# A change to a kernel

A Trainium2 kernel in Tile for eight cores. Each change is traced through the code before it is run; then its result is given, and at the end why.

## The inputs

From the reference program:

~~~python
kernel_name = 'mk_xattn_ffn_d1_seqx_r2_380688'
~~~

The reference program's inputs, by name, type and shape, before any split over the cores:

~~~text
x: bfloat16 [8, 512, 1024]
ctx_512: bfloat16 [8, 512, 256]
L0_ffn_select_weight: bfloat16 [8, 1024, 8]
L0_ffn_select_mean_diff: bfloat16 [8, 1024]
L0_ffn_imp_center: bfloat16 [8]
L0_ffn_imp_slope: bfloat16 [8]
L0_ffn_lora_update: bfloat16 [8, 1024, 8]
L0_ffn_lora_degen: bfloat16 [8, 1024, 8]
L0_ffn_bias_w: bfloat16 [8, 1024]
L0_ffn_debias_w: bfloat16 [8, 1024]
~~~

## The kernel

This version passes the check below.

~~~python
from contextlib import ExitStack
import concourse.bass as bass
from concourse import mybir
from concourse.kernels.custom_comms.operand import get_peer_info
from concourse.libnrt import ArmIdentity
BF = mybir.dt.bfloat16
F32 = mybir.dt.float32
ALU = mybir.AluOpType
ACTF = mybir.ActivationFunctionType
AX = mybir.AxisListType
ET = mybir.EngineType
E = 1024
EPS = 1e-5
SCALE = 1.0 / (32.0 ** 0.5)
KMAX2 = (75.0 / (32.0 * SCALE)) ** 2
CHUNKS = [(0, 1), (128, 1), (256, 1), (384, 1)]
def input_shard_spec():
    s = (("core_a", "core_b", "hbm"), None, None)
    return {"x": s, "ctx_512": s}
def chip(arm):
    base = int(arm) - int(arm) % 8
    by_rank = {a.logical % 8: a.pa for a in (ArmIdentity(base + j, n=512) for j in range(8))}
    return [by_rank[r] for r in range(8)]
def kernel(tc, ins, outs):
    nc = tc.nc
    x, ctx = ins["x"], ins["ctx_512"]
    out = outs[0]
    st = ExitStack()
    const = st.enter_context(tc.sbuf_pool(name="const", bufs=1))
    work = st.enter_context(tc.sbuf_pool(name="work", bufs=3))
    fx = st.enter_context(tc.sbuf_pool(name="fx", bufs=2))
    ptp = st.enter_context(tc.sbuf_pool(name="ptp", bufs=8))
    ps_s = st.enter_context(tc.psum_pool(name="ps_s", bufs=3))
    ps_o = st.enter_context(tc.psum_pool(name="ps_o", bufs=1))
    ps_m = st.enter_context(tc.psum_pool(name="ps_m", bufs=1))
    x_all = const.tile([128, 4, E], BF, name="x_all")
    x_sb = [x_all[:, i, :] for i in range(4)]
    c_sb = const.tile([128, 4, 256], BF, name="c_sb")
    nc.sync.dma_start(out=x_sb[0][:, 0:512], in_=x[0, 0:128, 0:512])
    nc.scalar.dma_start(out=c_sb[:], in_=ctx[0].rearrange("(p c) e -> p c e", p=128))
    nc.sync.dma_start(out=x_sb[0][:, 512:1024], in_=x[0, 0:128, 512:1024])
    for qc in range(1, 4):
        nc.sync.dma_start(out=x_sb[qc], in_=x[0, qc * 128:(qc + 1) * 128, :])
    w_raw = const.tile([128, 8, 4, 16], BF, name="w_raw")
    u_raw = const.tile([128, 8, 4, 16], BF, name="u_raw")
    g_raw = const.tile([128, 8, 4, 16], BF, name="g_raw")
    mdb = const.tile([24, E], BF, name="mdb")
    dgT = const.tile([72, E], BF, name="dgT")
    nc.sync.dma_start(out=mdb[0:8, :], in_=ins["L0_ffn_select_mean_diff"][:, :])
    nc.sync.dma_start(out=mdb[8:16, :], in_=ins["L0_ffn_debias_w"][:, :])
    nc.sync.dma_start(out=mdb[16:24, :], in_=ins["L0_ffn_bias_w"][:, :])
    for t_, nm in ((w_raw, "L0_ffn_select_weight"), (u_raw, "L0_ffn_lora_update"), (g_raw, "L0_ffn_lora_degen")):
        nc.sync.dma_start(out=t_[:].rearrange("p n j r -> p (n j) r"),
                          in_=ins[nm].ap().rearrange("n (j p b) s -> p (n j) (b s)", j=4, b=2))
    cen_b = const.tile([128, 8], BF, name="cen_b")
    slp_b = const.tile([128, 8], BF, name="slp_b")
    nc.sync.dma_start(out=cen_b[:], in_=ins["L0_ffn_imp_center"].ap().rearrange("(o n) -> o n", o=1).broadcast_to([128, 8]))
    nc.sync.dma_start(out=slp_b[:], in_=ins["L0_ffn_imp_slope"].ap().rearrange("(o n) -> o n", o=1).broadcast_to([128, 8]))
    xres = []
    for ci, (t0, s) in enumerate(CHUNKS):
        if s == 1:
            xres.append(x_sb[ci])
            continue
        n, fs = 128 // s, E // s
        xr = const.tile([128, fs], BF, name=f"xr{ci}")
        for i in range(s):
            nc.sync.dma_start(out=xr[i * n:(i + 1) * n, :], in_=x[0, t0:t0 + n, i * fs:(i + 1) * fs])
        xres.append(xr)
    ident = const.tile([128, 128], BF, name="ident")
    nc.gpsimd.memset(ident[:], 1.0)
    nc.gpsimd.affine_select(out=ident[:], in_=ident[:], compare_op=ALU.is_equal, fill=0.0, base=0,
                            pattern=[[-1, 128]], channel_multiplier=1)
    mhalf = const.tile([128, 1], F32, name="mhalf")
    nc.gpsimd.memset(mhalf[:], -0.5)
    zed = const.tile([128, 256], BF, name="zed")
    nc.vector.memset(zed[:], 0.0)
    kT = const.tile([128, 2, 4, 128], BF, name="kT")
    v_sb = const.tile([128, 4, 8, 33], BF, name="v_sb")
    nc.gpsimd.memset(v_sb[:], 1.0)
    qT = [const.tile([128, 8, 128], BF, name=f"qT{i}") for i in range(4)]
    def rstd(ve):
        rs = work.tile([128, 1], F32, tag="rs", name="rs")
        nc.gpsimd.tensor_tensor(out=rs[:], in0=ve[:], in1=mhalf[:], op=ALU.pow)
        return rs
    def prep_q(c):
        stt = work.tile([128, 2, 6], F32, tag="bst", name="bst")
        for hf in range(2):
            nc.vector.bn_stats(out=stt[:, hf, :], in_=x_sb[c][:, hf * 512:(hf + 1) * 512])
            if c and not hf:
                yield
        mv = work.tile([128, 2], F32, tag="mv", name="mv")
        nc.vector.bn_aggr(out=mv[:], in_=stt[:])
        ve = work.tile([128, 1], F32, tag="ve", name="ve")
        nc.vector.tensor_scalar_add(ve[:], mv[:, 1:2], EPS)
        rs = rstd(ve)
        yield
        q = [None, None]
        def norm(half):
            q[half] = work.tile([128, 4, 4, 32], BF, tag=f"q{half}", name="q")
            nc.vector.tensor_scalar(
                out=q[half][:].rearrange("p g v d -> p v g d"),
                in0=x_sb[c][:, half * 512:(half + 1) * 512].rearrange("p (v g d) -> p v g d", v=4, g=4),
                scalar1=mv[:, 0:1], scalar2=rs[:, 0:1], op0=ALU.subtract, op1=ALU.mult)
        def trans(half):
            pq = ps_m.tile([128, 4, 128], BF, tag="m", name="pq")
            for g in range(4):
                nc.tensor.transpose(pq[:, g, :], q[half][:, g].rearrange("p v d -> p (v d)"), ident[:])
            nc.vector.tensor_copy(qT[c][:, half * 4:half * 4 + 4, :], pq[:])
        norm(0)
        if c == 0:
            yield
        norm(1)
        yield
        trans(0)
        yield
        trans(1)
        yield
    pk = [ps_s.tile([128, 4, 128], BF, tag="s", name=f"pk{i}") for i in range(2)]
    pw = ps_s.tile([128, 256], F32, tag="s", name="pw")
    def warm(k):
        for _ in range(k):
            nc.tensor.matmul(pw[:], lhsT=zed[:, 0:128], rhs=zed[:], start=True, stop=True)
    def prep_k(half):
        for t in range(4):
            nc.tensor.transpose(pk[half][:, t, :], c_sb[:, t, half * 128:(half + 1) * 128], ident[:])
    def copy_k(half, copy):
        copy(kT[:, half], pk[half][:])
    blk4 = const.tile([128, 4], BF, name="blk4")
    ones1 = const.tile([128, 1], BF, name="ones1")
    nc.vector.memset(ones1[:], 1.0)
    ksq = [const.tile([128, 4, 128], BF, name=f"ksq{i}") for i in range(2)]
    unsafe = const.tile([1, 1], mybir.dt.int32, name="unsafe")
    def k_norms():
        nrm = ps_s.tile([128, 2, 4, 4], F32, tag="s", name="nrm")
        for half in range(2):
            for t in range(4):
                nc.tensor.matmul(nrm[:, half, t, :], lhsT=ksq[half][:, t, :], rhs=blk4[:], start=True, stop=True)
        big = work.tile([128, 32], BF, tag="big", name="big")
        nc.vector.tensor_scalar(out=big[:], in0=nrm[:].rearrange("p a b c -> p (a b c)"), scalar1=KMAX2, scalar2=None,
                                op0=ALU.is_gt)
        yield
        cnt = ps_s.tile([1, 32], F32, tag="s", name="cnt")
        nc.tensor.matmul(cnt[:], lhsT=ones1[:], rhs=big[:], start=True, stop=True)
        nc.vector.tensor_reduce(out=unsafe[:], in_=cnt[:], axis=AX.X, op=ALU.max)
        yield
    def exact_attention():
        with tc.For_i(0, 4) as c:
            def xs(c0, w):
                return x_all[:, bass.ds(c, 1), bass.ds(c0, w)].rearrange("p o f -> p (o f)")
            stt = fx.tile([128, 2, 6], F32, tag="bst", name="bst")
            for hf in range(2):
                nc.vector.bn_stats(out=stt[:, hf, :], in_=xs(hf * 512, 512))
            mv = fx.tile([128, 2], F32, tag="mv", name="mv")
            nc.vector.bn_aggr(out=mv[:], in_=stt[:])
            ve = fx.tile([128, 1], F32, tag="ve", name="ve")
            nc.vector.tensor_scalar_add(ve[:], mv[:, 1:2], EPS)
            rs = fx.tile([128, 1], F32, tag="rs", name="rs")
            nc.gpsimd.tensor_tensor(out=rs[:], in0=ve[:], in1=mhalf[:], op=ALU.pow)
            qx = fx.tile([128, 2, 4, 128], BF, tag="qx", name="qx")
            for half in range(2):
                q = fx.tile([128, 4, 4, 32], BF, tag="q", name="q")
                nc.vector.tensor_scalar(
                    out=q[:].rearrange("p g v d -> p v g d"),
                    in0=xs(half * 512, 512).rearrange("p (v g d) -> p v g d", v=4, g=4),
                    scalar1=mv[:, 0:1], scalar2=rs[:, 0:1], op0=ALU.subtract, op1=ALU.mult)
                pq = ps_m.tile([128, 4, 128], BF, tag="m", name="pq")
                for g in range(4):
                    nc.tensor.transpose(pq[:, g, :], q[:, g].rearrange("p v d -> p (v d)"), ident[:])
                nc.vector.tensor_copy(qx[:, half], pq[:])
            with tc.For_i(0, 2) as half:
                ks = fx.tile([128, 512], BF, tag="ks", name="ks")
                nc.vector.tensor_copy(ks[:], kT[:, bass.ds(half, 1)].rearrange("p o c k -> p (o c k)"))
                vs = fx.tile([128, 4, 4, 33], BF, tag="vs", name="vs")
                nc.vector.tensor_copy(vs[:], v_sb[:, :, bass.ds(half * 4, 4), :])
                with tc.For_i(0, 4) as g:
                    qs = fx.tile([128, 128], BF, tag="qs", name="qs")
                    nc.vector.tensor_copy(qs[:], qx[:, bass.ds(half, 1), bass.ds(g, 1)].rearrange("p a b k -> p (a b k)"))
                    for kvl in range(4):
                        b = kvl * 32
                        sx = ps_s.tile([128, 512], F32, tag="s", name="sx")
                        nc.tensor.matmul(sx[:], lhsT=qs[b:b + 32, :], rhs=ks[b:b + 32, :],
                                         start=True, stop=True, tile_position=(b, 0))
                        nm = fx.tile([128, 1], F32, tag="nm", name="nm")
                        nc.vector.tensor_reduce(out=nm[:], in_=sx[:], axis=AX.X, op=ALU.max)
                        nc.vector.tensor_scalar(out=nm[:], in0=nm[:], scalar1=-SCALE, scalar2=None, op0=ALU.mult)
                        px = fx.tile([128, 4, 128], BF, tag="px", name="px")
                        nc.scalar.activation(out=px[:].rearrange("p c k -> p (c k)"), in_=sx[:], func=ACTF.Exp,
                                             scale=SCALE, bias=nm[:, 0:1])
                        pp = ps_m.tile([128, 4, 128], BF, tag="m", name="pp")
                        for t in range(4):
                            nc.tensor.transpose(pp[:, t, :], px[:, t, :], ident[:])
                        pxT = fx.tile([128, 4, 128], BF, tag="pxT", name="pxT")
                        nc.vector.tensor_copy(pxT[:], pp[:])
                        ox = ps_o.tile([128, 33], F32, tag="o", name="ox")
                        for t in range(4):
                            nc.tensor.matmul(ox[:], lhsT=pxT[:, t, :],
                                             rhs=vs[:, t, kvl, :],
                                             start=(t == 0), stop=(t == 3))
                        rx = fx.tile([128, 1], F32, tag="rx", name="rx")
                        nc.vector.reciprocal(rx[:], ox[:, 32:33])
                        xc = xs(half * 512 + g * 32 + kvl * 128, 32)
                        nc.vector.scalar_tensor_tensor(out=xc, in0=ox[:, 0:32], scalar=rx[:, 0:1], in1=xc,
                                                       op0=ALU.mult, op1=ALU.add)
        nc.vector.memset(kT[:], 0.0)
        nc.vector.memset(v_sb[:, :, :, 0:32], 0.0)
    wall = const.tile([128, 8, 8, 17], BF, name="wall")
    crow = const.tile([2, 136], BF, name="crow")
    ones2 = const.tile([2, 128], BF, name="ones2")
    nc.vector.memset(ones2[:], 1.0)
    cen_s = const.tile([128, 8], F32, name="cen_s")
    blk = {}
    def prep_ffn():
        nc.gpsimd.tensor_tensor(out=cen_s[:], in0=cen_b[:], in1=slp_b[:], op=ALU.mult)
        nc.gpsimd.tensor_copy(wall[:, :, :, 0:8].rearrange("p k n s -> p n k s"),
                              w_raw[:].rearrange("p n j (b s) -> p n (j b) s", b=2))
        yield
        pm = ps_m.tile([128, 8, 24], BF, tag="m", name="pm")
        mv_ = mdb[:].rearrange("n (j p b) -> n j b p", j=4, b=2)
        for kb in range(8):
            nc.tensor.transpose(pm[:, kb, :], mv_[:, kb // 2, kb % 2, :], ident[0:24, 0:24])
        mdT = const.tile([128, 8, 24], BF, name="mdT")
        nc.vector.tensor_copy(mdT[:], pm[:])
        yield
        nc.gpsimd.tensor_scalar(out=wall[:, :, :, 8], in0=mdT[:, :, 0:8], scalar1=-2.0, scalar2=None, op0=ALU.mult)
        nc.gpsimd.tensor_copy(wall[:, :, :, 9:17].rearrange("p k n s -> p n k s"),
                              u_raw[:].rearrange("p n j (b s) -> p n (j b) s", b=2))
        msk = const.tile([16, 8, 17], F32, name="msk")
        nc.gpsimd.memset(msk[:], -1.0)
        nc.gpsimd.memset(msk[:, :, 8:9], -0.5)
        nc.gpsimd.affine_select(out=msk[:, :, 0:9], in_=msk[:, :, 0:9], compare_op=ALU.is_equal, fill=0.0, base=0,
                                pattern=[[-1, 8], [0, 9]], channel_multiplier=1)
        nc.gpsimd.affine_select(out=msk[:, :, 9:17], in_=msk[:, :, 9:17], compare_op=ALU.is_equal, fill=0.0, base=-8,
                                pattern=[[-1, 8], [0, 8]], channel_multiplier=1)
        ones16 = const.tile([16, 2], F32, name="ones16")
        nc.gpsimd.memset(ones16[:], 1.0)
        yield
        gal = const.tile([128, 8, 8, 9], BF, name="gal")
        nc.gpsimd.tensor_copy(gal[:, :, :, 0:8].rearrange("p k n h -> p n k h"),
                              g_raw[:].rearrange("p n j (b h) -> p n (j b) h", b=2))
        nc.gpsimd.tensor_copy(gal[:, :, :, 8], mdT[:, :, 16:24])
        yield
        pc = ps_m.tile([16, 8, 17], F32, tag="m", name="pc")
        for kb in range(8):
            nc.tensor.matmul(pc[:].rearrange("p n s -> p (n s)"), lhsT=mdT[:, kb, 0:16],
                             rhs=wall[:, kb].rearrange("p n s -> p (n s)"), start=(kb == 0), stop=(kb == 7))
        cm = const.tile([16, 8, 17], F32, name="cm")
        nc.vector.tensor_tensor(out=cm[:], in0=pc[:], in1=msk[:], op=ALU.mult)
        yield
        pb = ps_m.tile([2, 136], F32, tag="m", name="pb")
        nc.tensor.matmul(pb[:], lhsT=ones16[:], rhs=cm[:].rearrange("p n s -> p (n s)"), start=True, stop=True)
        chi = const.tile([2, 136], BF, name="chi")
        nc.vector.tensor_copy(chi[:], pb[:])
        nc.vector.scalar_tensor_tensor(out=crow[:], in0=chi[:], scalar=selrow[:, 0:1], in1=pb[:],
                                       op0=ALU.mult, op1=ALU.add)
        yield
        for hf in range(2):
            pd = ps_m.tile([72, 4, 128], BF, tag="m", name="pd")
            for kk in range(4):
                nc.tensor.transpose(pd[:, kk, :], gal[:, hf * 4 + kk].rearrange("p n h -> p (n h)"), ident[:])
            nc.vector.tensor_copy(dgT[:, hf * 512:hf * 512 + 512].rearrange("h (j p b) -> h j b p", j=2, b=2),
                                  pd[:].rearrange("h (j b) p -> h j b p", b=2))
            yield
    prio = const.tile([128, 8], F32, name="prio")
    nc.gpsimd.iota(prio[:], pattern=[[-1, 8]], base=8, channel_multiplier=0, allow_small_or_imprecise_dtypes=True)
    selrow = const.tile([2, 1], F32, name="selrow")
    nc.gpsimd.iota(selrow[:], pattern=[[0, 1]], base=0, channel_multiplier=-1, allow_small_or_imprecise_dtypes=True)
    NCH = len(CHUNKS)
    za = [const.tile([128, 8, 9], F32, name=f"za{ci}") for ci in range(NCH)]
    for ci in range(NCH):
        nc.vector.memset(za[ci][:, :, 8:9], 1.0)
    x2 = [const.tile([128, E // s], F32, name=f"x2_{ci}") for ci, (t0, s) in enumerate(CHUNKS)]
    PIECES = [[(0, E)]] * (NCH - 1) + [[(c0, 256) for c0 in range(0, E, 256)]]
    gat = [[const.tile([128, 8, w], BF, name=f"gat{ci}_{c0}") for c0, w in PIECES[ci]] for ci in range(NCH)]
    bst2 = [const.tile([128, 4 // s, 6], F32, name=f"bst2_{ci}") for ci, (t0, s) in enumerate(CHUNKS)]
    class Round:
        def __init__(self, ci, half, gp, left):
            self.ci, self.half, self.gp, self.left, self.po = ci, half, gp, left, None
    def groups():
        for ci, (t0, s) in enumerate(CHUNKS):
            if s == 1:
                for half in range(2):
                    for gp in range(2):
                        r = Round(ci, half, gp, 2)
                        for gi in range(2):
                            yield ci, r, half, gp * 2 + gi, 1
            else:
                for gp in range(2):
                    r = Round(ci, 0, gp, 2)
                    for half in range(2):
                        yield ci, r, half, gp * 2, 2
    def qk_exp(u):
        ci, r, half, g0, ng = u
        t0, s = CHUNKS[ci]
        n = 128 // s
        qc, off = t0 // 128, t0 % 128
        sc = [ps_s.tile([128, 2, 4, ng, n], F32, tag="s", name="sc") for _ in range(2)]
        for t in range(4):
            for kvl in range(4):
                b = kvl * 32
                nc.tensor.matmul(sc[kvl // 2][:, kvl % 2, t], lhsT=kT[b:b + 32, half, t, :],
                                 rhs=qT[qc][b:b + 32, half * 4 + g0:half * 4 + g0 + ng, off:off + n],
                                 start=True, stop=True, tile_position=(b, 0))
        pts = []
        while pre:
            pre.pop(0)()
        for i in range(2):
            pt = ptp.tile([128, 2, 4, ng, n], BF, tag="pt", name="pt")
            nc.scalar.activation(out=pt[:].rearrange("p a b c d -> p (a b c d)"),
                                 in_=sc[i][:].rearrange("p a b c d -> p (a b c d)"), func=ACTF.Exp, scale=SCALE)
            pts.append(pt)
        return pts
    def pv(u, pts):
        ci, r, half, g0, ng = u
        t0, s = CHUNKS[ci]
        n = 128 // s
        if r.po is None:
            r.po = ps_o.tile([128, 8, 33], F32, tag="o", name="po")
        part = half if s == 2 else 0
        for kvl in range(4):
            if kvl == 2:
                yield None
            for gi in range(ng):
                slot = kvl * 2 + (g0 + gi) % 2
                for t in range(4):
                    nc.tensor.matmul(r.po[part * n:part * n + n, slot, :], lhsT=pts[kvl // 2][:, kvl % 2, t, gi, :],
                                     rhs=v_sb[:, t, half * 4 + kvl, :], start=(t == 0), stop=(t == 3),
                                     tile_position=(0, part * n))
        r.left -= 1
        if r.left:
            yield None
            return
        rc = work.tile([128, 8], F32, tag="rc", name="rc")
        nc.vector.reciprocal(rc[:], r.po[:, :, 32])
        on = work.tile([128, 8, 32], F32, tag="on", name="on")
        nc.vector.tensor_tensor(out=on[:], in0=r.po[:, :, 0:32],
                                in1=rc[:].unsqueeze(2).broadcast_to([128, 8, 32]), op=ALU.mult)
        def fv(ap):
            hb = r.half * 512
            return ap[:, hb:hb + 512].rearrange("p (k g d) -> p k g d", k=4, g=2)[:, :, r.gp, :]
        eng = nc.vector if ci == len(CHUNKS) - 1 else nc.gpsimd
        eng.tensor_tensor(out=fv(x2[ci]), in0=fv(xres[ci]), in1=on[:].rearrange("p (k g) d -> p k (g d)", g=2),
                          op=ALU.add)
        def stats():
            nc.vector.bn_stats(out=bst2[ci][:, r.half * 2 + r.gp, :], in_=fv(x2[ci]))
        yield stats
    tail = [False]
    pre = []
    def pst(shape, dt, name):
        if tail[0]:
            return ps_s.tile(shape, dt, tag="s", name=name)
        return ps_m.tile(shape, dt, tag="m", name=name)
    def ffn(ci, cc):
        t0, s = CHUNKS[ci]
        n, fs, nb = 128 // s, E // s, 8 // s
        mv = work.tile([128, 2], F32, tag="mv2", name="mv2")
        nc.vector.bn_aggr(out=mv[:], in_=bst2[ci][:])
        ve = work.tile([128, 1], F32, tag="ve2", name="ve2")
        if s == 1:
            mean = mv[:, 0:1]
            nc.vector.tensor_scalar_add(ve[:], mv[:, 1:2], EPS)
        else:
            nc.vector.scalar_tensor_tensor(out=mv[:, 1:2], in0=mv[:, 0:1], scalar=mv[:, 0:1], in1=mv[:, 1:2],
                                           op0=ALU.mult, op1=ALU.add)
            yield
            pmv = pst([128, 2], F32, "pmv")
            nc.tensor.matmul(pmv[:], lhsT=blk[s][:], rhs=mv[:], start=True, stop=True)
            mvc = work.tile([128, 2], F32, tag="mvc", name="mvc")
            nc.vector.tensor_copy(mvc[:], pmv[:])
            mean = mvc[:, 0:1]
            nc.vector.scalar_tensor_tensor(out=ve[:], in0=mvc[:, 0:1], scalar=mvc[:, 0:1], in1=mvc[:, 1:2],
                                           op0=ALU.mult, op1=ALU.subtract)
            nc.vector.tensor_scalar(out=ve[:], in0=ve[:], scalar1=-1.0, scalar2=EPS, op0=ALU.mult, op1=ALU.add)
        rs = rstd(ve)
        hh = work.tile([128, 1], F32, tag="hh", name="hh")
        nc.vector.reciprocal(hh[:], ve[:])
        nc.vector.tensor_scalar(out=hh[:], in0=hh[:], scalar1=-E * EPS, scalar2=float(E), op0=ALU.mult, op1=ALU.add)
        yield
        h = work.tile([128, fs], BF, tag="h", name="h")
        nc.vector.tensor_scalar(out=h[:], in0=x2[ci][:], scalar1=mean, scalar2=rs[:, 0:1],
                                op0=ALU.subtract, op1=ALU.mult)
        yield
        hv = h[:].rearrange("t (j p b) -> t j b p", p=128, b=2)
        hT = work.tile([128, nb, 128], BF, tag="hT", name="hT")
        for l0 in range(0, nb, 4):
            ph = pst([128, 4, 128], BF, "ph")
            for lb in range(l0, l0 + 4):
                nc.tensor.transpose(ph[:, lb - l0, :], hv[:, lb // 2, lb % 2, :], ident[:])
            nc.vector.tensor_copy(hT[:, l0:l0 + 4], ph[:])
            yield
        pr = pst([128, 8, 17], F32, "pr")
        for i in range(s):
            nc.tensor.matmul(pr[i * n:i * n + n].rearrange("p n s -> p (n s)"), lhsT=ones2[:, 0:n], rhs=crow[:],
                             start=True, stop=False, tile_position=(0, i * n))
        for kb in range(8):
            src, lb = kb // nb, kb % nb
            for i in range(s):
                nc.tensor.matmul(pr[i * n:i * n + n].rearrange("p n s -> p (n s)"),
                                 lhsT=hT[:, lb, src * n:src * n + n],
                                 rhs=wall[:, kb].rearrange("p n s -> p (n s)"), start=False, stop=(kb == 7),
                                 tile_position=(0, i * n))
            if kb == 3:
                yield
        df = work.tile([128, 8, 8], F32, tag="df", name="df")
        nc.vector.tensor_copy(df[:], pr[:, :, 0:8])
        den = work.tile([128, 8], F32, tag="den", name="den")
        nc.vector.tensor_scalar_add(den[:], pr[:, :, 8], hh[:, 0:1])
        nc.vector.tensor_copy(za[ci][:, :, 0:8], pr[:, :, 9:17])
        nc.vector.tensor_tensor(out=df[:], in0=df[:], in1=df[:], op=ALU.mult)
        nc.vector.reciprocal(den[:], den[:])
        num = work.tile([128, 8], F32, tag="num", name="num")
        nc.vector.tensor_reduce(out=num[:], in_=df[:], axis=AX.X, op=ALU.add)
        nc.vector.tensor_tensor(out=den[:], in0=den[:], in1=slp_b[:], op=ALU.mult)
        nc.vector.tensor_tensor(out=num[:], in0=num[:], in1=den[:], op=ALU.mult)
        nc.vector.tensor_tensor(out=num[:], in0=num[:], in1=cen_s[:], op=ALU.subtract)
        ez = work.tile([128, 8], F32, tag="ez", name="ez")
        def expz():
            nc.scalar.activation(out=ez[:], in_=num[:], func=ACTF.Exp, scale=-1.0)
        yield
        if tail[0]:
            expz()
        else:
            pre.append(expz)
        yield
        dd = work.tile([128, 8], F32, tag="dd", name="dd")
        nc.vector.tensor_scalar_add(dd[:], ez[:], 1.0)
        dm = work.tile([128, 1], F32, tag="dm", name="dm")
        nc.vector.tensor_reduce(out=dm[:], in_=dd[:], axis=AX.X, op=ALU.min)
        oh = work.tile([128, 8], F32, tag="oh", name="oh")
        nc.vector.scalar_tensor_tensor(out=oh[:], in0=dd[:], scalar=dm[:, 0:1], in1=prio[:],
                                       op0=ALU.is_equal, op1=ALU.mult)
        gm = work.tile([128, 1], F32, tag="gm", name="gm")
        nc.vector.reciprocal(gm[:], dm[:])
        cm = work.tile([128, 1], F32, tag="cm", name="cm")
        nc.vector.tensor_reduce(out=cm[:], in_=oh[:], axis=AX.X, op=ALU.max)
        om = work.tile([128, 1], F32, tag="om", name="om")
        nc.gpsimd.tensor_scalar(out=om[:], in0=gm[:], scalar1=-1.0, scalar2=1.0, op0=ALU.mult, op1=ALU.add)
        dg = work.tile([128, 128], BF, tag="dg", name="dg")
        nc.gpsimd.tensor_scalar(out=dg[:], in0=ident[:], scalar1=om[:, 0:1], scalar2=None, op0=ALU.mult)
        nc.vector.tensor_scalar(out=oh[:], in0=oh[:], scalar1=cm[:, 0:1], scalar2=gm[:, 0:1],
                                op0=ALU.is_equal, op1=ALU.mult)
        z = work.tile([128, 72], BF, tag="z", name="z")
        nc.vector.tensor_tensor(out=z[:].rearrange("p (n s) -> p n s", s=9), in0=za[ci][:],
                                in1=oh[:].unsqueeze(2).broadcast_to([128, 8, 9]), op=ALU.mult)
        yield
        pz = pst([72, n], BF, "pz")
        nc.tensor.transpose(pz[:], z[0:n, :], ident[0:n, 0:n])
        zT = work.tile([72, n], BF, tag="zT", name="zT")
        nc.vector.tensor_copy(zT[:], pz[:])
        yield
        for pi, (c0, w) in enumerate(PIECES[ci]):
            y = gat[ci][pi]
            for c1 in range(0, w, 256):
                cs = c0 + c1
                pf = pst([128, 256], F32, "pf")
                nc.tensor.matmul(pf[:], lhsT=zT[:], rhs=dgT[:, cs:cs + 256], start=True, stop=False)
                nc.tensor.matmul(pf[:], lhsT=dg[:], rhs=h[:, cs:cs + 256], start=False, stop=True)
                nc.vector.tensor_tensor(out=y[:, 0, c1:c1 + 256], in0=pf[:], in1=x2[ci][:, cs:cs + 256], op=ALU.add)
                if c1 + 256 < w:
                    yield
            sem = cc.sems[ci + pi]
            for arm in tc.SwitchCoreId([ET.Pool], n=256):
                rank = arm.logical % 8
                pas = chip(arm)
                if rank == 0:
                    cc.wait_entry_barrier(synchronizes=[y[:, 1:8, :]])
                    cc.wait_inc(sem, sum(get_peer_info(pas[r], pas[0]).peer_dma_mask.bit_count()
                                         for r in range(1, 8)), acquire=[y[:, 1:8, :]])
                else:
                    p = get_peer_info(arm.pa, pas[0])
                    cc.remote_dma(y[:, rank, :], y[:, 0, :], remote_sem=sem, pid=p.peer_pid,
                                  routing_id=p.peer_routing_id, dma_engine_mask=p.peer_dma_mask)
            for arm in tc.SwitchCoreId([ET.SP], n=256):
                if arm.logical % 8 == 0:
                    nc.sync.dma_start(out=out[:, t0:t0 + n, c0:c0 + w].rearrange("r t f -> t r f"), in_=y[:])
            yield
    with tc.collective(replica_groups=[list(range(8))], shared_outs=[g[:, 1:8, :] for gs in gat for g in gs],
                       sems=sum(len(p) for p in PIECES)) as cc:
        A, B, C = 0, 1, 2
        sched = {}
        def plan(gen, k0, *when):
            for dk, slot in when:
                sched.setdefault((k0 + dk, slot), []).append(gen)
        def run(k, slot):
            for gen in sched.pop((k, slot), []):
                next(gen, None)
        man = tc.manual_schedule(engines={ET.PE, ET.Activation, ET.DVE, ET.Pool})
        man.__enter__()
        pq0 = prep_q(0)
        next(pq0)
        nc.vector.tensor_reduce(out=blk4[:], in_=ident[:].rearrange("p (k d) -> p k d", d=32), axis=AX.X, op=ALU.max)
        warm(6)
        prep_k(0)
        prep_k(1)
        for hf in range(2):
            nc.scalar.activation(out=ksq[hf][:], in_=pk[hf][:], func=ACTF.Square)
        copy_k(1, nc.scalar.copy)
        copy_k(0, nc.vector.tensor_copy)
        nc.gpsimd.tensor_copy(v_sb[:, :, :, 0:32], c_sb[:].rearrange("p c (k d) -> p c k d", d=32))
        kn = k_norms()
        next(pq0)
        next(kn)
        next(pq0)
        next(kn)
        next(pq0)
        flag = nc.values_load(unsafe[0:1, 0:1], min_val=0, max_val=128)
        with tc.If(flag > 0, preferred_fallthrough_block=False):
            exact_attention()
        plan(pq0, 1, (0, A))
        plan(prep_q(1), 0, (1, C), (2, A), (3, A), (4, A), (5, A))
        plan(prep_ffn(), 0, (0, B), (0, C), (1, B), (2, C), (6, C), (7, C), (8, A), (8, C))
        for c in (2, 3):
            plan(prep_q(c), 8 * c - 7, (1, A), (1, B), (3, B), (5, A), (5, C))
        us = list(groups())
        D = 2
        pts = []
        last = {}
        for k, u in enumerate(us):
            last[u[0]] = k
        todo = []
        for k in range(len(us) + D):
            if k < len(us):
                pts.append(qk_exp(us[k]))
            else:
                tail[0] = True
            pvg = pv(us[k - D], pts[k - D]) if k >= D else None
            run(k, A)
            if pvg:
                next(pvg)
            for g_ in todo:
                g_()
            run(k, B)
            f = next(pvg) if pvg else None
            todo = [f] if f else []
            run(k, C)
            if k >= D:
                ci = us[k - D][0]
                if last[ci] == k - D:
                    plan(ffn(ci, cc), k, (1, C), (2, A), (2, C), (3, A), (3, C), (4, A), (4, C), (5, C), (6, B),
                         (6, C), (7, A), (7, C), (8, A), (8, B))
            if k == len(us) - 1:
                man.__exit__(None, None, None)
        for g_ in todo:
            g_()
        for key in sorted(sched):
            run(*key)
    st.close()
~~~

## The check

Each version is built for the chip and then run in the instruction-level simulator with its race detector on. The run must end, and the outputs must be finite and agree with the reference within bounds. A version can fail by a data race, a semaphore race, a deadlock, NaN or inf, wrong values, a read of memory that it has not written, or a refusal by the build. The simulator fills memory that was never written with NaN and refuses most reads of bytes that still belong to an earlier tile. Tile gives a tile its slot at its first write; tiles of one tag take their slots in the order in which the code first writes them, while other ready work may be reordered; a deadlock over slots is found when the kernel is built. The race detector takes semaphore waits and drains, with what follows from them, as order. Queue order serves between TensorE's matmuls and transposes, except in the row-tile case below; on another engine it does not order a compute instruction's write after an earlier compute instruction's read, whatever the distance. It also counts as data races, when nothing orders them, two engines on one PSUM bank and 32-partition quadrant, reads included; two matmuls from different row tiles of one tiling mode into one bank and quadrant; and two Pool instructions in which different Q7 cores both read or both write the same 16 partitions, the cores being counted from each operand's start partition. A wait on an engine's compute instruction covers its earlier compute instructions. Most reads of SBUF or PSUM bytes last written under another tensor's name are refused, padding included.

## Change 1, to the kernel above

~~~diff
--- before.py
+++ after.py
@@ -83,6 +83,7 @@
         nc.gpsimd.tensor_tensor(out=rs[:], in0=ve[:], in1=mhalf[:], op=ALU.pow)
         return rs
     def prep_q(c):
+        neng = nc.gpsimd if c > 1 else nc.vector
         stt = work.tile([128, 2, 6], F32, tag="bst", name="bst")
         for hf in range(2):
             nc.vector.bn_stats(out=stt[:, hf, :], in_=x_sb[c][:, hf * 512:(hf + 1) * 512])
@@ -97,7 +98,7 @@
         q = [None, None]
         def norm(half):
             q[half] = work.tile([128, 4, 4, 32], BF, tag=f"q{half}", name="q")
-            nc.vector.tensor_scalar(
+            neng.tensor_scalar(
                 out=q[half][:].rearrange("p g v d -> p v g d"),
                 in0=x_sb[c][:, half * 512:(half + 1) * 512].rearrange("p (v g d) -> p v g d", v=4, g=4),
                 scalar1=mv[:, 0:1], scalar2=rs[:, 0:1], op0=ALU.subtract, op1=ALU.mult)
@@ -243,6 +244,8 @@
         for kb in range(8):
             nc.tensor.matmul(pc[:].rearrange("p n s -> p (n s)"), lhsT=mdT[:, kb, 0:16],
                              rhs=wall[:, kb].rearrange("p n s -> p (n s)"), start=(kb == 0), stop=(kb == 7))
+            if kb == 3:
+                yield
         cm = const.tile([16, 8, 17], F32, name="cm")
         nc.vector.tensor_tensor(out=cm[:], in0=pc[:], in1=msk[:], op=ALU.mult)
         yield
@@ -337,12 +340,17 @@
         def fv(ap):
             hb = r.half * 512
             return ap[:, hb:hb + 512].rearrange("p (k g d) -> p k g d", k=4, g=2)[:, :, r.gp, :]
-        eng = nc.vector if ci == len(CHUNKS) - 1 else nc.gpsimd
+        closing = r.half == 1 and r.gp == 1
+        eng = nc.vector if closing or ci == len(CHUNKS) - 1 else nc.gpsimd
         eng.tensor_tensor(out=fv(x2[ci]), in0=fv(xres[ci]), in1=on[:].rearrange("p (k g) d -> p k (g d)", g=2),
                           op=ALU.add)
         def stats():
             nc.vector.bn_stats(out=bst2[ci][:, r.half * 2 + r.gp, :], in_=fv(x2[ci]))
-        yield stats
+        if eng is nc.vector:
+            stats()
+            yield None
+        else:
+            yield stats
     tail = [False]
     pre = []
     def pst(shape, dt, name):
@@ -381,12 +389,14 @@
         yield
         hv = h[:].rearrange("t (j p b) -> t j b p", p=128, b=2)
         hT = work.tile([128, nb, 128], BF, tag="hT", name="hT")
-        for l0 in range(0, nb, 4):
-            ph = pst([128, 4, 128], BF, "ph")
+        ph = pst([128, 8, 128], BF, "ph")
+        for l0 in range(0, 8, 4):
             for lb in range(l0, l0 + 4):
-                nc.tensor.transpose(ph[:, lb - l0, :], hv[:, lb // 2, lb % 2, :], ident[:])
-            nc.vector.tensor_copy(hT[:, l0:l0 + 4], ph[:])
-            yield
+                nc.tensor.transpose(ph[:, lb, :], hv[:, lb // 2, lb % 2, :], ident[:])
+            if not tail[0] and l0 == 0:
+                yield
+            nc.vector.tensor_copy(hT[:, l0:l0 + 4], ph[:, l0:l0 + 4])
+        yield
         pr = pst([128, 8, 17], F32, "pr")
         for i in range(s):
             nc.tensor.matmul(pr[i * n:i * n + n].rearrange("p n s -> p (n s)"), lhsT=ones2[:, 0:n], rhs=crow[:],
@@ -505,25 +515,20 @@
         flag = nc.values_load(unsafe[0:1, 0:1], min_val=0, max_val=128)
         with tc.If(flag > 0, preferred_fallthrough_block=False):
             exact_attention()
-        plan(pq0, 1, (0, A))
-        plan(prep_q(1), 0, (1, C), (2, A), (3, A), (4, A), (5, A))
-        plan(prep_ffn(), 0, (0, B), (0, C), (1, B), (2, C), (6, C), (7, C), (8, A), (8, C))
+        plan(pq0, 1, (0, C))
+        plan(prep_q(1), 0, (1, C), (2, B), (3, B), (4, C), (6, C))
+        plan(prep_ffn(), 0, (0, B), (2, C), (3, B), (4, B), (5, B), (5, C), (7, B), (7, C), (8, B))
         for c in (2, 3):
-            plan(prep_q(c), 8 * c - 7, (1, A), (1, B), (3, B), (5, A), (5, C))
+            plan(prep_q(c), 8 * (c - 1), (0, B), (3, C), (4, C), (6, C), (10, B))
         us = list(groups())
-        D = 2
         pts = []
-        last = {}
-        for k, u in enumerate(us):
-            last[u[0]] = k
         todo = []
-        for k in range(len(us) + D):
+        for k in range(len(us) + 1):
             if k < len(us):
                 pts.append(qk_exp(us[k]))
             else:
                 tail[0] = True
-            pvg = pv(us[k - D], pts[k - D]) if k >= D else None
-            run(k, A)
+            pvg = pv(us[k - 1], pts[k - 1]) if k else None
             if pvg:
                 next(pvg)
             for g_ in todo:
@@ -531,16 +536,12 @@
             run(k, B)
             f = next(pvg) if pvg else None
             todo = [f] if f else []
+            if k and k % 8 == 0:
+                plan(ffn(k // 8 - 1, cc), k, (0, C), (1, B), (2, C), (3, B), (4, B), (4, C), (5, B), (6, C), (7, B),
+                     (7, C), (8, B), (8, C), (9, B))
             run(k, C)
-            if k >= D:
-                ci = us[k - D][0]
-                if last[ci] == k - D:
-                    plan(ffn(ci, cc), k, (1, C), (2, A), (2, C), (3, A), (3, C), (4, A), (4, C), (5, C), (6, B),
-                         (6, C), (7, A), (7, C), (8, A), (8, B))
             if k == len(us) - 1:
                 man.__exit__(None, None, None)
-        for g_ in todo:
-            g_()
         for key in sorted(sched):
             run(*key)
     st.close()
~~~

### Trace

1. The hunks, in order.
 - `prep_q`: `neng` is `nc.gpsimd` for c = 2, 3. It writes `q0`/`q1` (work, 3 slots) from `x_sb[c]`, `mv`, `rs`.
 - `prep_ffn`: a `yield` after kb 3 of the `pc` chain (ps_m, one slot).
 - `pv`: the closing round's residual add goes to `nc.vector`, and its `stats()` runs inline when `eng is nc.vector`.
 - `ffn`: one `ph` [128, 8, 128] replaces two [128, 4, 128]; there is a yield between halves only outside the tail.
 - Schedule: slot A is dropped, the lag goes from 2 to 1, all plans are new, `run(k, C)` follows the `plan` of `ffn`, and the final `todo` loop is removed.

2. `prep_q` on Pool. All operands are SBUF: `x_sb[c]` bf16, `mv[:, 0:1]` and `rs[:, 0:1]` both F32, so the two pointer scalars share a dtype. The access is partition plus three dims, as in the `wall` copies already on Pool. Every operand starts at partition 0 and spans 128, so core k touches only 16k..16k+15, the same for the `pow` that writes `rs`. Tile orders `mv` (DVE) and `q` (to PE). No cross-core access arises.

3. Do the `prep_q` stages meet their readers? For c > 0 the stages are: bn_stats 0; the rest to `rs`; both norms; `trans(0)`; `trans(1)`.
 - c = 1: `trans(0)` at (4,C), `trans(1)` at (6,C); the first reader is `qk_exp` at k = 8.
 - c = 2, base 8: (14,C) and (18,B); half 0 is read at 16, half 1 at 20.
 - c = 3, base 16: (22,C) and (26,B); read at 24 and 28.
 - c = 0: four `next` calls reach `trans(0)`; `trans(1)` is at (1,C), read at k = 4.
 All writes precede the reads in program order.

4. `prep_ffn` now has nine stages against nine entries: `cen_s` and `wall` at (0,B), `pm` (2,C), `msk` (3,B), `gal` (4,B), `pc` first half (5,B), second half and `cm` (5,C), `pb` and `crow` (7,B), `pd` (7,C) and (8,B). The `pc` matmuls read `wall[:, kb]`, whose columns 8 and 9:17 are written at (3,B): in time. `crow` and `dgT` are complete by (8,B).

5. `ffn` stage count for chunks 0 to 2: aggr, `h`, `ph` first half, `ph` rest, `pr` first half, `pr` rest with `num`, `expz`, `dd`..`z`, `pz`, then four column blocks: 13. The plan has 13 entries. With k0 = 8: (8,C), (9,B), (10,C), (11,B), (12,B), (12,C), (13,B), (14,C), (15,B), (15,C), (16,B), (16,C), (17,B). Stage 13 sends `gat` before its yield, so no send is lost. `crow` is read at (12,B), `dgT` at (15,C), both after step 4's writes.

6. Is `ez` written before it is read? Stage 7 at (k0+5,B) appends `expz`; `qk_exp(k0+6)` pops it; stage 8 at (k0+6,C) reads `ez`. For k0 = 24 that is 29, 30, 30, before the tail begins at 32. The order holds.

7. Can the single ps_m slot deadlock under the manual order? A tile open across a yield must see no other ps_m first write meanwhile.
 - `pc` is open (5,B) to (5,C): `prep_q(1)` uses (4,C) and (6,C).
 - `ph` is open (10,C)-(11,B), (18,C)-(19,B), (26,C)-(27,B). The transposes at (18,B) and (26,B) come just before those openings, not inside.
 - `pr` is open (12,B)-(12,C), (20,B)-(20,C), (28,B)-(28,C): nothing else is there.
 - Others open and close in one stage, (14,C) and (22,C) included.
 So each holder's last read precedes the next first write in program order, and no cycle can form.

8. The shared `ph` bank. Size: 8 × 128 × 2 = 2048 bytes, exactly one bank; in ps_s the slot is 4096 bytes (`sc` is 2·4·128·4), so it fits. Banks: 3 × 2 + 1 + 1 = 8, unchanged. PE writes `ph[:, 4..7]` while DVE copies `ph[:, 0:4]` in the same bank and quadrants: a collision? They belong to one tile, and Tile serialises any same-bank pair of two engines within a tensor, so transposes 4 to 7 wait for the copy, which waits only for 0 to 3. The Trainium skill's PSUM page says 2-byte transposes overwrite and never accumulate, and each run here is 128 elements at an aligned start, so the first half's data is not disturbed.

9. The lag of 1 and `po`. At k = 1 `pv(us[0])` uses `pts[0]`; rounds close at k = 2, 4, 6, 8, up to 32. `ps_o` has one slot; the next `po` is first written one trip after the DVE reads of the previous one, so no cycle. ptp holds at most four live tiles of its eight. `sc` of unit k reuses a slot freed by the exps of unit k − 1, which need only earlier QK matmuls.

10. Statistics. Chunk 0 rounds at k = 2, 4, 6 have `todo` stats run at k = 3, 5, 7 between the two `next(pvg)` calls; the closing one at k = 8 runs inline. `bn_aggr` is at (8,C), after `plan`, so all four parts of `bst2[0]` exist. Chunk 3 runs everything on `nc.vector`, so nothing remains in `todo` after k = 32 and the removed loop had nothing left to run. This rests on `eng is nc.vector` comparing equal for two attribute reads; were a new object returned each time, `bst2[ci][:, 3]` would be read unwritten. The `Bass` attributes are described as engine handles of one core object, which favours identity, though the property itself is not printed.

11. The tail. At k = 32 `tail[0]` is set, so `ffn(2)` stages 11 and 12 take `pf` from ps_s, and stage 13 is at (33,B). `ffn(3)` is planned at 32 and starts at (32,C). Without the `ph` yield it has aggr, `h`, `ph`, `pr`, `pr` rest, `expz`, `dd`, `pz`, and four pieces: 12 stages for 13 entries, the last call merely ending the generator. `sorted(sched)` keeps (33,B), (34,C), (35,B) and so on in order. `po` of the final round is open across `man.__exit__` at k = 31; `pts` tiles cross it as well, and dependencies are tracked by tile either way.

12. Work slots and cores. `rs` is shared by `prep_q` and `ffn` but opens in the prologue and at (2,B), (8,C), (11,C), (16,C), (19,C), (24,C), (32,C) and is read within about a trip; three slots suffice. `h` lives (9,B)-(17,B) while the next starts at (17,B): two live. On rank 0, Pool blocks in `cc.wait_inc` at (17,B), ahead of the norm at (20,C); the peers send chunk 0 without needing that norm, so the wait ends. The semaphores `cc.sems[ci + pi]` stay one per piece, 0 to 6.

13. Weighing. The riskiest new access is the half-tile read of `ph` beside PE writes in the same bank, closed by Tile's same-bank ordering within `ph`; next is the inline `stats()`, closed by `if eng is nc.vector:` given stable engine handles. Stage counts, deadlines and the one-slot pool all come out consistent, so the forecast is that the version passes.

Verdict before the run: it passes the check (chance of passing: 85 in 100).

### Result

The version passed the check.

## Why change 1 passed

A near version deadlocked:

~~~text
concourse.bass_interp.DeadlockException: Deadlock detected!
Tile pq_700 (needed by I-701, InstMatmult from kernel.py::108) is waiting for a slot of tag 'm' of pool 'ps_m' (bufs=1); all of that tag's slots are held by pc_687.
If the tiles on a line above must be live at the same time, raise bufs= for their tag or give some of them another tag.
Core 0, ins I-702, InstMatmult from kernel.py::108 deadlocked waiting for instruction I-701, InstMatmult from kernel.py::108 to start in instruction I-702
Core 0, ins I-703, InstMatmult from kernel.py::108 deadlocked waiting for instruction I-702, InstMatmult from kernel.py::108 to start in instruction I-703
[cut]
~~~

From that version to this one:

~~~diff
--- before.py
+++ after.py
@@ -517,6 +517,6 @@
             exact_attention()
         plan(pq0, 1, (0, C))
-        plan(prep_q(1), 0, (1, C), (2, B), (3, B), (5, C), (6, C))
-        plan(prep_ffn(), 0, (0, B), (2, C), (3, B), (4, B), (5, B), (6, B), (7, B), (7, C), (8, B))
+        plan(prep_q(1), 0, (1, C), (2, B), (3, B), (4, C), (6, C))
+        plan(prep_ffn(), 0, (0, B), (2, C), (3, B), (4, B), (5, B), (5, C), (7, B), (7, C), (8, B))
         for c in (2, 3):
             plan(prep_q(c), 8 * (c - 1), (0, B), (3, C), (4, C), (6, C), (10, B))
~~~

The easiest place to break was the single slot of `ps_m` (`bufs=1`, tag `m`). The new `if kb == 3:` / `yield` leaves `pc` half accumulated across two schedule entries. Its slot is freed only after `cm` is computed, in the second entry.

In the passing version, `prep_ffn` runs those entries at (5, B) and (5, C), while `prep_q(1)` makes its two `pq` tiles at (4, C) and (6, C). No other `m` tile is first written while `pc` is open.

The near version put the halves of `pc` at (5, B) and (6, B), and `trans(0)` of `prep_q(1)` at (5, C), between them. Its message says that `pq_700` waits for a slot held by `pc_687`. Under `tc.manual_schedule` the `pq` transposes stand ahead of the remaining `pc` matmuls on the PE, so the slot could never be released.

The rule, from the code's `bufs=1` and the message, is that under `tc.manual_schedule` a tile of a one-slot tag held across a yield must finish before an engine that still has to access it first writes another tile of that tag. The other open spans, `ph` at (10, C) to (11, B) and `pr` at (12, B) to (12, C) with their repeats, are free of other `m` tiles too.

On a chip. No chip run of this version is shown, and a pass in the simulator leaves that open.

The trace in hindsight. The forecast was right. Step 7 decided it: `pc` open (5, B) to (5, C), with `pq` at (4, C) and (6, C).

Step 12 is false in "Pool blocks in `cc.wait_inc` at (17,B)": by default the call only declares a count and holds no engine; later reads of `y[:, 1:8, :]` wait.

Step 9 is false in part: "`sc` of unit k reuses a slot freed by the exps of unit k − 1". With three slots and two tiles per unit, in steady state the first `sc` takes the slot of unit k − 2's second tile; only the second takes one from unit k − 1.

Step 10 rested on a guess about `eng is nc.vector`. The pass settles it: otherwise the closing `bst2` part would come after `bn_aggr`.

To carry over. When a yield is added inside an accumulation on a one-slot tag, list the schedule entries between the tile's first write and its last read, and check that no other tile of that tag is first written there.
